# A change to a kernel

A Trainium2 kernel in Tile for eight cores. Each change is traced through the code before it is run; then its result is given, and at the end why.

## The inputs

From the reference program:

~~~python
kernel_name = 'mk_audio_tower_d2_tok_audfeat512_r4_1dc763'
~~~

The reference program's inputs, by name, type and shape, before any split over the cores:

~~~text
x: bfloat16 [64, 256, 64]
L0_tok_weight: bfloat16 [128, 192]
L0_tok_bias: bfloat16 [1, 128]
L0_attn_W_v: bfloat16 [128, 128]
L0_attn_W_theta: bfloat16 [128, 128]
L0_ffn_Wq: bfloat16 [1024, 128]
L0_ffn_bq: bfloat16 [1024]
L0_ffn_keys: bfloat16 [8, 2, 128, 64]
L0_ffn_w_down_embed: bfloat16 [16384, 128]
L0_ffn_w_up_embed: bfloat16 [16384, 128]
L1_attn_Wq: bfloat16 [128, 512]
L1_attn_Wk: bfloat16 [128, 512]
L1_attn_Wv: bfloat16 [128, 512]
L1_attn_Wo: bfloat16 [512, 128]
L1_attn_bo: bfloat16 [128]
L1_ffn_attn_w: bfloat16 [128, 1]
L1_ffn_attn_b: bfloat16 [1]
L1_ffn_gate_w: bfloat16 [128, 8]
L1_ffn_gate_b: bfloat16 [8]
L1_ffn_w1: bfloat16 [8, 128, 512]
L1_ffn_b1: bfloat16 [8, 512]
L1_ffn_w2: bfloat16 [8, 512, 128]
L1_ffn_b2: bfloat16 [8, 128]
~~~

## The kernel

This version passes the check below. Parts that the changes do not touch are left out, as marked.

~~~python
import numpy as np
import ml_dtypes
import concourse.bass as bass
import concourse.tile as tile
from concourse import mybir
BF = mybir.dt.bfloat16
F32 = mybir.dt.float32
I32 = mybir.dt.int32
U32 = mybir.dt.uint32
ALU = mybir.AluOpType
ACTF = mybir.ActivationFunctionType
AX = mybir.AxisListType
PSUM = bass.MemoryType.PSUM
DRAM = bass.MemoryType.DRAM
B, S, D = 8, 85, 128
N = B * S
HALF = 4 * S
def input_shard_spec():
    return {"x": (("core_a", "core_b", "hbm"), None, None)}
class K:
    def __init__(self, tc, ins, outs):
        self.tc, self.nc, self.ins, self.outs = tc, tc.nc, ins, outs
    def const(self, arr, dt, name):
        nc = self.nc
        t = self.wp.tile(list(arr.shape), dt, name=name)
        src = nc.inline_tensor(arr, name="c_" + name)
        nc.scalar.dma_start(out=t[:], in_=src[tuple(slice(None) for _ in arr.shape)])
        return t
    def pin(self):
        self.nc.scalar.preload_act_table_set("natural_log_exp_and_others")
    def bankpair(self):
        return self.psX.tile([128, 2, 512], F32, name="px2")
    def bank(self, dt=F32):
        return self.psM.tile([128, 512 if dt == F32 else 1024], dt, name="pm")
    def bankc(self, dt=F32):
        return self.psC.tile([128, 512 if dt == F32 else 1024], dt, name="pc")
    def layernorm(self, h, out, lo, hi):
        nc = self.nc
        n = hi - lo
        hb = self.lp.tile([128, HALF], BF, name="ln_hb")
        nc.scalar.copy(hb[:, 0:n], h[:, lo:hi])
        ps = self.bankpair()
        mp, vp = ps[:, 0, 0:n], ps[:, 1, 0:n]
        nc.tensor.matmul(mp, self.onesd[:], hb[:, 0:n], start=True, stop=True)
        xc = self.lp.tile([128, HALF], F32, name="ln_xc")
        nc.vector.tensor_tensor(out=xc[:, 0:n], in0=h[:, lo:hi], in1=mp, op=ALU.subtract)
        yield
        nc.scalar.activation(out=hb[:, 0:n], in_=xc[:, 0:n], func=ACTF.Square)
        nc.tensor.matmul(vp, self.onesd[:], hb[:, 0:n], start=True, stop=True)
        rs = self.lp.tile([128, HALF], F32, name="ln_rs")
        yield
        nc.scalar.activation(out=rs[:, 0:n], in_=vp, func=ACTF.Ln, bias=self.eps[:])
        nc.scalar.activation(out=rs[:, 0:n], in_=rs[:, 0:n], func=ACTF.Exp, scale=-0.5)
        nc.vector.tensor_tensor(out=out[:, lo:hi], in0=xc[:, 0:n], in1=rs[:, 0:n], op=ALU.mult)
    def run(self):
        tc, nc, ins = self.tc, self.nc, self.ins
        from contextlib import ExitStack
        with ExitStack() as es:
            P = lambda **k: es.enter_context(tc.tile_pool(**k))
            T = dict(reuse_waits="tile")
            self.wp = P(name="w", bufs=1)
            self.dp = P(name="dram", bufs=1, space=DRAM)
            self.lp = P(name="lnp", bufs=2, **T)
            self.ip = P(name="gidx", bufs=1, **T)
            self.gp = P(name="g", bufs=4, **T)
            self.gt2 = P(name="g2", bufs=2, **T)
            with ExitStack() as ds:
                D = lambda **k: ds.enter_context(tc.tile_pool(**k))
                self.pw = D(name="pw", bufs=1, **T)
                self.sp = D(name="ps", bufs=2, **T)
                with (tc.tile_pool(name="fw", bufs=1, **T) as self.fw, tc.tile_pool(name="fs", bufs=2, **T) as self.fs,
                      tc.tile_pool(name="wdn", bufs=4, **T) as self.wdp, tc.tile_pool(name="il", bufs=3, **T) as self.ilp, ExitStack() as pst):
# ... lines 73 to 75 left out
                    for _ in zip(self.front(0), self.front(1)):
                        pass
                    self.peer_weights()
                    self.build_tables()
# ... lines 80 to 84 left out
            with tc.tile_pool(name="bw", bufs=1, **T) as self.bw, tc.tile_pool(name="bs", bufs=4, **T) as self.sp, ExitStack() as pst:
                self.psum(pst, "b", 2, 2, 2)
                self.load_back()
                with tc.manual_schedule(engines={mybir.EngineType.PE, mybir.EngineType.Activation, mybir.EngineType.DVE}):
# ... lines 89 to 91 left out
                    for _ in self.experts(a0, a1):
                        pass
                    for _ in self.back(b0, b1):
                        pass
                    for _ in self.experts(b0, b1):
                        pass
    def drive(self, gen):
        for cost in gen:
            self.clock += cost
            if cost:
                self.step()
    def step(self):
        live = []
        for c in self.live:
            if next(c, None) is not None:
                live.append(c)
        self.live = live
        if self.gchunks and self.gpos <= self.clock and not self.live:
            self.start_chunk()
    def start_chunk(self):
        c = self.gather_chunk(*self.gchunks.pop(0))
        next(c)
        self.live.append(c)
        self.gpos += 7.8
    def flush(self, n):
        while self.gchunks and self.gchunks[0][0] < n:
            self.clock = max(self.clock, self.gpos)
            self.step()
        while self.live:
            self.step()
    def psum(self, stack, tag, x, m, c):
        for n, b in (("psX", x), ("psM", m), ("psC", c)):
            setattr(self, n, stack.enter_context(self.tc.tile_pool(name=n + tag, bufs=b, space=PSUM, reuse_waits="tile")))
    def setup(self):
        tc, nc, ins, wp = self.tc, self.nc, self.ins, self.wp
        bf = ml_dtypes.bfloat16
        self.pin()
        self.xt = [self.fw.tile([S, 4, 192], BF, name="xt%d" % k) for k in range(2)]
        for k in (1, 0):
            nc.sync.dma_start(out=self.xt[k][:], in_=ins["x"][4 * k:4 * k + 4, 0:255, :].rearrange("b (n t) d -> n b (t d)", t=3))
        self.tw = self.fw.tile([128, 192], BF, name="tw")
        nc.scalar.dma_start(out=self.tw[:], in_=ins["L0_tok_weight"][:, :])
        self.identb = self.const(np.eye(128).astype(bf), BF, "identb")
        self.wv0 = self.fw.tile([128, 2, 128], BF, name="wv0")
        nc.scalar.dma_start(out=self.wv0[:, 0, :], in_=ins["L0_attn_W_theta"][:, :])
        nc.scalar.dma_start(out=self.wv0[:, 1, :], in_=ins["L0_attn_W_v"][:, :])
        self.tb = self.fw.tile([1, 128], BF, name="tb")
        nc.scalar.dma_start(out=self.tb[:], in_=ins["L0_tok_bias"][:, :])
        self.onesd = wp.tile([128, 128], BF, name="onesd")
        nc.vector.memset(self.onesd[:], 1.0 / 128)
        self.ones = wp.tile([128, HALF], BF, name="ones")
        nc.vector.memset(self.ones[:], 1.0)
        self.eps = wp.tile([128, 1], F32, name="eps")
        nc.vector.memset(self.eps[:], 1e-5)
        self.keys = self.fw.tile([128, 16, 64], BF, name="keys")
        nc.sync.dma_start(out=self.keys[:], in_=ins["L0_ffn_keys"].rearrange("h c e f -> e (h c) f"))
        self.pwq = self.fw.tile([128, 8, 128], BF, name="pwq")
        nc.sync.dma_start(out=self.pwq[:], in_=ins["L0_ffn_Wq"].rearrange("(h p) d -> p h d", p=128))
        self.pbq = self.fw.tile([8, 128], BF, name="pbq")
        nc.scalar.dma_start(out=self.pbq[:], in_=ins["L0_ffn_bq"].rearrange("(h p) -> h p", p=128))
        self.codes = wp.tile([128, 128], I32, name="codes")
        nc.gpsimd.iota(self.codes[:], [[1, 128]], base=0, channel_multiplier=0)
        self.identf = self.const(np.eye(128).astype(np.float32), F32, "identf")
        self.wdn, self.wu = [], self.pw.tile([128, 128, 128], BF, name="wu")
        wd = ins["L0_ffn_w_down_embed"].rearrange("(i j) d -> i j d", j=128)
        wu = ins["L0_ffn_w_up_embed"].rearrange("(i j) d -> i j d", j=128)
        for c in range(8):
            js = slice(c * 16, c * 16 + 16)
            nc.sync.dma_start(out=self.wu[:, js, :], in_=wu[:, js, :])
            t = self.wdp.tile([128, 16, 128], BF, name="wdn")
            nc.sync.dma_start(out=t[:], in_=wd[:, js, :])
            self.wdn.append(t)
        self.table = self.dp.tile([16384, 256], BF, name="table")
        self.iota = self.pw.tile([128, 128, CP], BF, name="iota")
        nc.gpsimd.iota(self.iota[:], [[1, 128], [0, CP]], base=0, channel_multiplier=0, allow_small_or_imprecise_dtypes=True)
    def load_back(self):
        nc, ins, wp = self.nc, self.ins, self.bw
        bf = ml_dtypes.bfloat16
        def row(name, n, src):
            t = wp.tile([1, n], BF, name=name)
            nc.sync.dma_start(out=t[:], in_=src)
            return t
        one = lambda ap: ap.rearrange("(a b) -> a b", a=1)
        self.aw = []
        for k in "qkv":
            t = wp.tile([128, 512], BF, name="aw" + k)
            nc.sync.dma_start(out=t[:], in_=ins["L1_attn_W" + k][:, :])
            self.aw.append(t)
        self.awo = wp.tile([128, 4, 128], BF, name="awo")
# ... lines 181 to 192 left out
        self.fgw = wp.tile([128, 8], BF, name="fgw")
        nc.sync.dma_start(out=self.fgw[:], in_=ins["L1_ffn_gate_w"][:, :])
        bb = wp.tile([40, 128], BF, name="bb")
        nc.sync.dma_start(out=bb[0:32, :], in_=ins["L1_ffn_b1"].rearrange("e (c p) -> (e c) p", p=128))
        nc.sync.dma_start(out=bb[32:40, :], in_=ins["L1_ffn_b2"][:, :])
        self.w1 = wp.tile([128, 8, 512], BF, name="w1")
        nc.sync.dma_start(out=self.w1[:], in_=ins["L1_ffn_w1"].rearrange("e d h -> d e h"))
        self.w2 = wp.tile([128, 32, 128], BF, name="w2")
        nc.sync.dma_start(out=self.w2[:], in_=ins["L1_ffn_w2"].rearrange("e (c p) o -> p (e c) o", p=128))
        pt = self.bank(BF)
        nc.tensor.transpose(pt[:, 0:40], bb[:], self.identb[0:40, 0:40])
        self.b12 = wp.tile([128, 40], F32, name="b12")
# ... lines 205 to 207 left out
        self.awb = wp.tile([128, 128], BF, name="awb")
        nc.vector.tensor_copy(out=self.awb[:], in_=pa[:, 0:128])
        self.fabr = wp.tile([1, 128], BF, name="fabr")
        nc.vector.tensor_copy(out=self.fabr[:], in_=self.fab[:].to_broadcast([1, 128]))
        nc.tensor.matmul(pa[:, 128:136], self.ones[0:1, 0:128], self.fgb[:], start=True, stop=True)
        self.gbb = wp.tile([128, 8], F32, name="gbb")
        nc.vector.tensor_copy(out=self.gbb[:], in_=pa[:, 128:136])
        self.xn1 = wp.tile([128, N], BF, name="xn1")
        self.xn2 = wp.tile([128, N], BF, name="xn2")
        self.gates = wp.tile([128, 8, 8], F32, name="gates")
    def front_weights(self):
        nc = self.nc
        self.wt1 = self.fw.tile([128, 128], BF, name="wt1")
        self.wt2 = self.fw.tile([64, 128], BF, name="wt2")
        self.wtv = self.fw.tile([128, 256], BF, name="wtv")
        pt = self.bank(BF)
# ... lines 224 to 230 left out
        self.h = self.wp.tile([128, N], F32, name="h")
        self.q = self.wp.tile([128, N], BF, name="q")
        self.xn0 = self.fw.tile([128, N], BF, name="xn0")
        self.onesS = self.fw.tile([S, S], BF, name="onesS")
        nc.vector.memset(self.onesS[:], 1.0 / S)
    def front(self, hf):
        nc, sp = self.nc, self.fs
# ... lines 238 to 244 left out
        s1 = sp.tile([128, 4, S], BF, name="s1")
        s2 = sp.tile([64, 4, S], BF, name="s2")
# ... lines 247 to 254 left out
        for _ in self.layernorm(h, xn, lo, hi):
            yield
        tv = sp.tile([S, 4, 256], BF, name="tv")
        pv = self.bankpair()
        for j in range(4):
            b = hf * 4 + j
            nc.tensor.matmul(pv[0:S, j // 2, (j % 2) * 256:(j % 2) * 256 + 256], xn[:, b * S:b * S + S], self.wtv[:], start=True, stop=True)
        nc.scalar.copy(tv[:, 0:2, :], pv[0:S, 0, :].rearrange("p (a b) -> p a b", a=2))
        nc.vector.tensor_copy(out=tv[:, 2:4, :], in_=pv[0:S, 1, :].rearrange("p (a b) -> p a b", a=2))
        yield
        pk = self.bank()
        for j in range(4):
            nc.tensor.matmul(pk[:, j * 128:j * 128 + 128], tv[:, j, 0:128], tv[:, j, 128:256], start=True, stop=True)
        kv = sp.tile([128, 4, 128], BF, name="kv")
        nc.scalar.mul(kv[:], pk[:].rearrange("p (a b) -> p a b", a=4), 1.0 / (S * float(np.sqrt(128.0))))
        po = self.bankc()
        for j in range(4):
            b = hf * 4 + j
            o = po[:, j * S:j * S + S]
            nc.tensor.matmul(o, tv[:, j, 128:256], self.onesS[:], start=True, stop=False)
            nc.tensor.matmul(o, kv[:, j, :], xn[:, b * S:b * S + S], start=False, stop=True)
        nc.vector.tensor_tensor(out=h[:, lo:hi], in0=h[:, lo:hi], in1=po[:, 0:HALF], op=ALU.add)
        yield
        for _ in self.layernorm(h, q, lo, hi):
            yield
        yield
    def peer_weights(self):
        nc, wp = self.nc, self.wp
        kt = self.fw.tile([128, 8, 128], BF, name="kt")
        pt = self.bankc(BF)
        for hh in range(8):
            nc.tensor.transpose(pt[:, hh * 128:(hh + 1) * 128], self.keys[:, 2 * hh:2 * hh + 2, :].rearrange("e c f -> e (c f)"), self.identb[:])
        nc.vector.tensor_copy(out=kt[:], in_=pt[:].rearrange("p (a b) -> p a b", a=8))
        pb = self.bank(BF)
        nc.tensor.transpose(pb[:, 0:8], self.pbq[:], self.identb[0:8, 0:8])
        bq = self.fw.tile([128, 8], BF, name="bqT")
        nc.vector.tensor_copy(out=bq[:], in_=pb[:, 0:8])
        M = self.pw.tile([128, 8, 2, 128], BF, name="M")
        bias = self.pw.tile([1, 8, 2, 128], BF, name="bias")
        for g in range(2):
            pm = self.bankpair()
            for j in range(4):
                hh = g * 4 + j
                for c in range(2):
                    pr = slice(c * 64, c * 64 + 64)
                    nc.tensor.matmul(pm[:, c, j * 128:(j + 1) * 128], self.pwq[pr, hh, :], kt[pr, hh, :], start=True, stop=True)
            src = pm[:].rearrange("p c (a b) -> p a c b", a=4)
            nc.scalar.copy(M[:, g * 4:g * 4 + 4, 0, :], src[:, :, 0, :])
            nc.vector.tensor_copy(out=M[:, g * 4:g * 4 + 4, 1, :], in_=src[:, :, 1, :])
        for g in range(2):
            pm = self.bankpair()
            for j in range(4):
                hh = g * 4 + j
                for c in range(2):
                    pr = slice(c * 64, c * 64 + 64)
                    nc.tensor.matmul(pm[0:1, c, j * 128:(j + 1) * 128], bq[pr, hh:hh + 1], kt[pr, hh, :], start=True, stop=True)
            nc.scalar.copy(bias[:, g * 4:g * 4 + 4, :, :], pm[0:1].rearrange("p c (a b) -> p a c b", a=4))
        self.M, self.bias = M, bias
    def build_tables(self):
        nc = self.nc
        tv = self.table[:, :].rearrange("(i j) (s d) -> i j s d", j=128, s=2)
        self.wdT = self.pw.tile([128, 128, 128], BF, name="wdT")
        for c in range(8):
            js = slice(c * 16, c * 16 + 16)
            il = self.ilp.tile([128, 16, 2, 128], BF, name="il")
# ... lines 320 to 322 left out
            for k in range(2):
# ... lines 324 to 326 left out
                dst = self.wdT[:, c * 16 + k * 8:c * 16 + k * 8 + 8, :]
                nc.scalar.copy(dst, pt[:].rearrange("p (a b) -> p a b", b=128))
    def route(self, n0, T, ex):
        nc, sp = self.nc, self.sp
        Mf = self.M[:].rearrange("d h c e -> d (h c e)")
        bf = self.bias[:].rearrange("d h c e -> d (h c e)")
        v = sp.tile([128, 8, 2, 8], F32, name="v16")
        for j in range(4):
            if j % 2 == 0:
                pp = self.bankpair()
            ps = pp[:, j % 2, :]
            nc.tensor.matmul(ps[0:T, :], self.q[:, n0:n0 + T], Mf[:, j * 512:(j + 1) * 512], start=True, stop=False)
            nc.tensor.matmul(ps[0:T, :], self.ones[0:1, 0:T], bf[:, j * 512:(j + 1) * 512], start=False, stop=True)
            sc = sp.tile([128, 4, 128], I32, name="sc")
            nc.vector.scalar_tensor_tensor(out=sc[0:T], in0=ps[0:T, :].bitcast(I32).rearrange("p (a b) -> p a b", a=4), scalar=-128, in1=self.codes[0:T].unsqueeze(1).to_broadcast([T, 4, 128]), op0=ALU.bitwise_and, op1=ALU.bitwise_or)
            for g in range(4):
                nc.vector.max(out=v[0:T, j * 2 + g // 2, g % 2, :], in_=sc[0:T, g, :].bitcast(F32))
        c1 = sp.tile([128, 8, 8], I32, name="c1")
        c2 = sp.tile([128, 8, 8], I32, name="c2")
        nc.vector.tensor_scalar(out=c1[0:T], in0=v[0:T, :, 0, :].bitcast(I32), scalar1=127, scalar2=7, op0=ALU.bitwise_and, op1=ALU.logical_shift_left)
        nc.vector.tensor_scalar(out=c2[0:T], in0=v[0:T, :, 1, :].bitcast(I32), scalar1=127, scalar2=None, op0=ALU.bitwise_and)
        sm = sp.tile([128, 8, 20], F32, name="sm")
        cc = sp.tile([128, 8, 20], I32, name="cc")
        for (a0, na, nb, o) in ((0, 1, 8, 0), (1, 1, 4, 8), (2, 2, 2, 12), (4, 4, 1, 16)):
            shp = [T, 8, na, nb]
            def bc(ap_a, ap_b):
                return ap_a.unsqueeze(3).to_broadcast(shp), ap_b.unsqueeze(2).to_broadcast(shp)
            if na == 1:
                A = lambda t: t.to_broadcast([T, 8, nb])
                sa, sb = v[0:T, :, 0, a0:a0 + 1].to_broadcast([T, 8, nb]), v[0:T, :, 1, 0:nb]
                ca, cb = c1[0:T, :, a0:a0 + 1].to_broadcast([T, 8, nb]), c2[0:T, :, 0:nb]
                so, co = sm[0:T, :, o:o + nb], cc[0:T, :, o:o + nb]
            elif nb == 1:
                sa, sb = v[0:T, :, 0, a0:a0 + na], v[0:T, :, 1, 0:1].to_broadcast([T, 8, na])
                ca, cb = c1[0:T, :, a0:a0 + na], c2[0:T, :, 0:1].to_broadcast([T, 8, na])
                so, co = sm[0:T, :, o:o + na], cc[0:T, :, o:o + na]
            else:
                sa, sb = bc(v[0:T, :, 0, a0:a0 + na], v[0:T, :, 1, 0:nb])
                ca, cb = bc(c1[0:T, :, a0:a0 + na], c2[0:T, :, 0:nb])
                so = sm[0:T, :, o:o + 4].rearrange("p h (a b) -> p h a b", a=na)
                co = cc[0:T, :, o:o + 4].rearrange("p h (a b) -> p h a b", a=na)
            nc.vector.tensor_tensor(out=so, in0=sa, in1=sb, op=ALU.add)
            nc.vector.tensor_tensor(out=co, in0=ca, in1=cb, op=ALU.bitwise_or)
        nc.vector.scalar_tensor_tensor(out=sm[0:T].bitcast(I32), in0=sm[0:T].bitcast(I32), scalar=-16384, in1=cc[0:T], op0=ALU.bitwise_and, op1=ALU.bitwise_or)
        top = sp.tile([128, 8, 8], F32, name="top")
        for hh in range(8):
            nc.vector.max(out=top[0:T, hh, :], in_=sm[0:T, hh, :])
        code = self.ip.tile([128, 8, 8], I32, name="code%d" % n0)
        nc.vector.tensor_scalar(out=code[0:T], in0=top[0:T].bitcast(I32), scalar1=16383, scalar2=None, op0=ALU.bitwise_and)
        nc.vector.tensor_scalar(out=top[0:T].bitcast(I32), in0=top[0:T].bitcast(I32), scalar1=-16384, scalar2=8192, op0=ALU.bitwise_and, op1=ALU.bitwise_or)
        nc.vector.tensor_tensor(out=ex[0:T], in0=top[0:T], in1=top[0:T, :, 0:1].to_broadcast([T, 8, 8]), op=ALU.subtract)
        return code
    def soft(self, name):
        nc = self.nc
        ex = self.ip.tile([128, 3, 8, 8], F32, name="ex" + name)
        nc.gpsimd.memset(ex[:], 0.0)
        return ex
    def softmax(self, ex):
        nc = self.nc
        nc.scalar.activation(out=ex[:], in_=ex[:], func=ACTF.Exp)
        es = self.sp.tile([128, 3, 8], F32, name="es")
        nc.vector.tensor_reduce(out=es[:], in_=ex[:], axis=AX.X, op=ALU.add)
        nc.vector.reciprocal(out=es[:], in_=es[:])
        wt = self.sp.tile([128, 3, 64], BF, name="wt")
        nc.vector.tensor_tensor(out=wt[:].rearrange("p r (h k) -> p r h k", h=8), in0=ex[:], in1=es[:].unsqueeze(3).to_broadcast([128, 3, 8, 8]), op=ALU.mult)
        return wt
    def gather_idx(self, n0, T, code):
        nc, sp = self.nc, self.sp
        P = T // 2
        cw = sp.tile([128, 64], F32, name="cw")
        nc.vector.tensor_copy(out=cw[0:T, :].rearrange("p (h k) -> p h k", h=8), in_=code[0:T])
        pt = self.bank()
        nc.tensor.transpose(pt[0:64, 0:T], cw[0:T, :], self.identf[0:T, 0:T])
        idx = self.ip.tile([128, 64], U32, name="idx%d" % n0)
        pv = pt[0:64, 0:T].rearrange("p (a t) -> p a t", t=2)
        for t in range(2):
            nc.vector.tensor_copy(out=idx[t * 64:t * 64 + 64, 0:P], in_=pv[:, :, t])
        return idx
    def gather_wm(self, n0, T, wt, idx):
        nc, sp = self.nc, self.sp
        P = T // 2
        wm = self.ip.tile([128, 64, 2], BF, name="wm%d" % n0)
        nc.vector.memset(wm[:], 0.0)
        pt = self.bank(BF)
        nc.tensor.transpose(pt[0:64, 0:T], wt[0:T, :], self.identb[0:T, 0:T])
        pv = pt[0:64, 0:T].rearrange("p (a t) -> p a t", t=2)
        for t in range(2):
            nc.vector.tensor_copy(out=wm[t * 64:t * 64 + 64, 0:P, t], in_=pv[:, :, t])
        return [(n0 + 2 * c0, min(CH, P - c0), idx, wm, c0) for c0 in range(0, P, CH)]
    def gather_chunk(self, n0, n, idx, wm, c0):
        nc = self.nc
        g = self.gp.tile([128, CH, 256], BF, name="g")
        for j in range(n):
            nc.gpsimd.indirect_dma_start(out=g[:, j, :], out_offset=None, in_=self.table[:, :], in_offset=bass.IndirectOffsetOnAxis(ap=idx[:, c0 + j:c0 + j + 1], axis=0))
        pg = self.bank(BF)
        for j in range(n):
            nc.tensor.transpose(pg[:, j * 128:(j + 1) * 128], g[:, j, 0:128], self.identb[:])
        gt = self.gt2.tile([128, CH, 128], BF, name="gt")
        nc.scalar.copy(gt[:, 0:n, :], pg[:, 0:n * 128].rearrange("p (a b) -> p a b", b=128))
        yield 1
        pxo = self.bank()
        px, po = pxo[:, 0:2 * n], pxo[:, 32:32 + 2 * n]
        for j in range(n):
            nc.tensor.matmul(px[:, 2 * j:2 * j + 2], gt[:, j, :], self.q[:, n0 + 2 * j:n0 + 2 * j + 2], start=True, stop=True)
        ge = self.gt2.tile([128, 2 * CH], BF, name="ge")
        if self.in_back:
            x = self.gt2.tile([128, 2 * CH], F32, name="gex")
            u = self.gt2.tile([128, 2 * CH], F32, name="geu")
            x, u = x[:, 0:2 * n], u[:, 0:2 * n]
            nc.vector.tensor_copy(out=x, in_=px)
            nc.vector.tensor_tensor(out=u, in0=x, in1=x, op=ALU.mult)
            nc.vector.tensor_scalar(out=u, in0=u, scalar1=0.044715, scalar2=1.0, op0=ALU.mult, op1=ALU.add)
            nc.vector.tensor_tensor(out=u, in0=u, in1=x, op=ALU.mult)
            nc.scalar.activation(out=u, in_=u, func=ACTF.Exp, scale=-2.0 * float(np.sqrt(2.0 / np.pi)))
            nc.vector.tensor_scalar(out=u, in0=u, scalar1=1.0, scalar2=None, op0=ALU.add)
            nc.vector.reciprocal(out=u, in_=u)
            nc.vector.tensor_tensor(out=ge[:, 0:2 * n], in0=u, in1=x, op=ALU.mult)
        else:
            nc.scalar.activation(out=ge[:, 0:2 * n], in_=px, func=ACTF.Gelu_apprx_tanh)
        V = self.gt2.tile([128, 2 * CH], BF, name="V")
        nc.vector.tensor_tensor(out=V[:, 0:2 * n], in0=ge[:, 0:2 * n], in1=wm[:, c0:c0 + n, :].rearrange("p a t -> p (a t)"), op=ALU.mult)
        yield 1
        for j in range(n):
            nc.tensor.matmul(po[:, 2 * j:2 * j + 2], g[:, j, 128:256], V[:, 2 * j:2 * j + 2], start=True, stop=True)
        hv = self.h[:, n0:n0 + 2 * n]
        nc.vector.tensor_tensor(out=hv, in0=hv, in1=po, op=ALU.add)
    def dense_ij(self, n0, T, code):
        nc, sp = self.nc, self.sp
        P = T // 2
        ij = sp.tile([128, 2, 64], I32, name="ij")
        cf = code[0:T].rearrange("p h k -> p (h k)")
        nc.vector.tensor_scalar(out=ij[0:T, 0, :], in0=cf, scalar1=7, scalar2=None, op0=ALU.logical_shift_right)
        nc.vector.tensor_scalar(out=ij[0:T, 1, :], in0=cf, scalar1=127, scalar2=None, op0=ALU.bitwise_and)
        cw = sp.tile([128, 2, 64], BF, name="cwb")
        nc.vector.tensor_copy(out=cw[0:T], in_=ij[0:T])
        pt = self.bank(BF)
        nc.tensor.transpose(pt[:, 0:T], cw[0:T].rearrange("p a b -> p (a b)"), self.identb[0:T, 0:T])
        ijw = self.ip.tile([128, 3, 64], BF, name="ijw%d" % n0)
        for k in range(2):
            pv = pt[k * 64:k * 64 + 64, 0:T].rearrange("p (a t) -> p a t", t=2)
            for t in range(2):
                nc.vector.tensor_copy(out=ijw[t * 64:t * 64 + 64, k, 0:P], in_=pv[:, :, t])
        return ijw
    def dense_w(self, T, wt, ijw):
        nc = self.nc
        P = T // 2
        pt = self.bank(BF)
        nc.tensor.transpose(pt[0:64, 0:T], wt[0:T, :], self.identb[0:T, 0:T])
        pv = pt[0:64, 0:T].rearrange("p (a t) -> p a t", t=2)
        for t in range(2):
            nc.vector.tensor_copy(out=ijw[t * 64:t * 64 + 64, 2, 0:P], in_=pv[:, :, t])
    def dense_x(self, n0, T, gx):
        nc = self.nc
        for j0 in range(0, 128, 8):
            ps = self.bankpair()
            for j in range(8):
                nc.tensor.matmul(ps[:, j // 4, (j % 4) * T:(j % 4 + 1) * T], self.wdT[:, j0 + j, :], self.q[:, n0:n0 + T], start=True, stop=True)
            nc.scalar.activation(out=gx[:, 0:T, j0:j0 + 8].rearrange("p n (a j) -> p a j n", a=2), in_=ps[:, :, 0:4 * T].rearrange("p a (j n) -> p a j n", n=T), func=ACTF.Gelu_apprx_tanh)
            yield 1
    def onehot(self, k, c0):
        nc = self.nc
        cn = min(CP, DT[k][1] // 2 - c0)
        A = self.op.tile([128, 128, CP], BF, name="ohA")
        Bm = self.op.tile([128, 128, CP], BF, name="ohB")
        bc = lambda m: self.ijw[k][:, m, c0:c0 + cn].unsqueeze(1).to_broadcast([128, 128, cn])
        io = self.iota[:, :, 0:cn]
        self.AB = A, Bm
        nc.vector.tensor_tensor(out=A[:, :, 0:cn], in0=io, in1=bc(0), op=ALU.is_equal)
        yield
        nc.vector.tensor_tensor(out=A[:, :, 0:cn], in0=A[:, :, 0:cn], in1=bc(2), op=ALU.mult)
        yield
        nc.vector.tensor_tensor(out=Bm[:, :, 0:cn], in0=io, in1=bc(1), op=ALU.is_equal)
    def g_matmul(self, k, c0, g0, n, AB):
        A, Bm = AB
        pg = self.bankpair()
        for j in range(n):
            for t in range(2):
                pr = slice(t * 64, t * 64 + 64)
                self.nc.tensor.matmul(pg[:, t, j * 128:(j + 1) * 128], A[pr, :, g0 + j], Bm[pr, :, g0 + j], start=True, stop=True)
        return pg
    def g_apply(self, pg, k, c0, g0, n, direct):
        nc = self.nc
        src = pg[:, :, 0:n * 128].rearrange("p t (j e) -> p j t e", e=128)
        r0 = 2 * (c0 + g0)
        gv = self.gx[k][:, r0:r0 + 2 * n, :]
        if direct:
            gq = gv.rearrange("p (j t) e -> p j t e", t=2)
            nc.vector.tensor_tensor(out=gq, in0=src, in1=gq, op=ALU.mult)
        else:
            gs = self.op.tile([128, 8, 128], BF, name="gs")
            nc.scalar.copy(gs[:, 0:2 * n, :].rearrange("p (j t) e -> p j t e", t=2), src)
            nc.vector.tensor_tensor(out=gv, in0=gs[:, 0:2 * n, :], in1=gv, op=ALU.mult)
    def up(self, k):
        nc = self.nc
        n0, T = DT[k]
        po = self.bankc()
        for j in range(128):
            nc.tensor.matmul(po[:, 0:T], self.wu[:, j, :], self.gx[k][:, 0:T, j], start=(j == 0), stop=(j == 127))
            if j % 8 == 7:
                yield 1
        nc.vector.tensor_tensor(out=self.h[:, n0:n0 + T], in0=self.h[:, n0:n0 + T], in1=po[:, 0:T], op=ALU.add)
    def dense(self):
        nc, tc = self.nc, self.tc
        self.in_back = False
        self.gchunks, self.live = [], []
        self.clock, self.gpos = 0.0, 0.0
        self.gx = gx = [self.gxp.tile([128, 114, 128], BF, name="gx") for _ in DT[:2]]
        xg = [self.dense_x(*DT[k], gx[k]) for k in range(2)]
        def xs(k, n):
            for _ in range(n):
                next(xg[k], None)
        exg, exd = self.soft("g"), self.soft("d")
        idx = []
        for k, t in enumerate(GT):
            code = self.route(*t, exg[:, k])
            idx.append(self.gather_idx(*t, code))
            xs(0, 5)
        wt = self.softmax(exg)
        for k, t in enumerate(GT):
            self.gchunks += self.gather_wm(*t, wt[:, k, :], idx[k])
        xs(0, 16)
        ijw = self.ijw = []
        for k, t in enumerate(DT):
            code = self.route(*t, exd[:, k])
            ijw.append(self.dense_ij(*t, code))
            for _ in self.gather_chunk(*self.gchunks.pop(0)):
                pass
            xs(1, 5)
        wt = self.softmax(exd)
        for k, t in enumerate(DT):
            self.dense_w(t[1], wt[:, k, :], ijw[k])
        xs(1, 16)
        self.clock = self.gpos = 0.0
        E = mybir.EngineType
        with tc.manual_schedule(engines={E.PE, E.Activation, E.DVE}):
            chunks = [(k, c0) for k, t in enumerate(DT) for c0 in range(0, t[1] // 2, CP)]
            for _ in self.onehot(*chunks[0]):
                pass
            AB = {chunks[0]: self.AB}
            groups = []
            for ci, (k, c0) in enumerate(chunks):
                cn = min(CP, DT[k][1] // 2 - c0)
                groups += [(ci, k, c0, g0, min(4, cn - g0)) for g0 in range(0, cn, 4)]
            oh, ohk = None, None
            ups, x2 = [], None
            pg = self.g_matmul(*groups[0][1:], AB[chunks[0]])
            for i, (ci, k, c0, g0, n) in enumerate(groups):
                if g0 == 0:
                    if oh is not None:
                        for _ in oh:
                            pass
                    oh = None
                    if ci + 1 < len(chunks):
                        oh, ohk = self.onehot(*chunks[ci + 1]), chunks[ci + 1]
                        next(oh)
                        AB[ohk] = self.AB
                last = i + 1 == len(groups) or groups[i + 1][0] != ci
                if last and oh is not None:
                    for _ in oh:
                        pass
                    oh = None
                self.g_apply(pg, k, c0, g0, n, i % 4 == 3)
                if i + 1 < len(groups):
                    nx = groups[i + 1]
                    pg = self.g_matmul(*nx[1:], AB[chunks[nx[0]]])
                if oh is not None:
                    next(oh, None)
                for _ in range(2 if i % 15 == 14 else 1):
                    if ups and next(ups[0], None) is None:
                        ups.pop(0)
                    if x2 is not None:
                        next(x2, None)
                if i + 1 == len(groups) or groups[i + 1][1] != k:
                    for u in ups:
                        for _ in u:
                            pass
                    ups = [self.up(k)]
                    x2 = None
                    if k == 0:
                        gx.append(gx[0])
                        x2 = self.dense_x(*DT[2], gx[0])
                self.clock += 1.75
                self.step()
            for u in ups:
                for _ in u:
                    pass
            while self.live:
                self.live = [c for c in self.live if next(c, None) is not None]
        self.in_back = True
    def back(self, b0, b1):
# ... lines 617 to 621 left out
        for _ in self.layernorm(self.h, xn, lo, hi):
            pass
        yield 3.0
        ek = self.sp.tile([128, 4, HALF], BF, name="ek")
        at = self.sp.tile([128, 4, HALF], BF, name="at")
# ... lines 627 to 633 left out
        live = []
        tick = 0
        while todo or live:
            if tick % 2 == 0 and todo:
                c = todo.pop(0)
                live.append([0, self.attn_seq(c * S, c * S - lo, ek, at)])
            for e in sorted(live, key=lambda e: (1, 4, 6, 7, 2, 3, 5, 0).index(e[0])):
                next(e[1])
                e[0] += 1
            live = [e for e in live if e[0] < 8]
            tick += 1
            yield 1.3
        po = self.bankc()
        for c in range(4):
            nc.tensor.matmul(po[:, 0:n], self.awo[:, c, :], at[:, c, 0:n], start=(c == 0), stop=False)
        nc.tensor.matmul(po[:, 0:n], self.abo[:], self.ones[0:1, 0:n], start=False, stop=True)
        nc.vector.tensor_tensor(out=self.h[:, lo:hi], in0=po[:, 0:n], in1=self.h[:, lo:hi], op=ALU.add)
        yield 1.0
        self.gate(b0, b1)
        yield 8.0
    def attn_seq(self, c0, l0, ek, at):
        nc, sp = self.nc, self.sp
        xs = self.xn1[:, c0:c0 + S]
        ls = slice(l0, l0 + S)
        pqv = self.bankpair()
        nc.tensor.matmul(pqv[0:S, 0, :], xs, self.aw[0][:], start=True, stop=True)
        nc.tensor.matmul(pqv[0:S, 1, :], xs, self.aw[2][:], start=True, stop=True)
        va = sp.tile([S, 8, 65], BF, name="va")
        nc.vector.memset(va[:, :, 64:65], 1.0)
        nc.scalar.copy(va[:, :, 0:64], pqv[0:S, 1, :].rearrange("p (h e) -> p h e", h=8))
        pq = pqv[0:S, 0, :].rearrange("p (h e) -> p h e", h=8)
        qm = sp.tile([S, 8], F32, name="qm")
        nc.vector.tensor_reduce(out=qm[:], in_=pq, axis=AX.X, op=ALU.max)
        yield 1
        qs = sp.tile([S, 8, 64], F32, name="qs")
        nc.vector.tensor_tensor(out=qs[:], in0=pq, in1=qm[:].unsqueeze(2).to_broadcast([S, 8, 64]), op=ALU.subtract)
        qe = sp.tile([S, 8, 64], BF, name="qe")
        nc.scalar.activation(out=qe[:], in_=qs[:], func=ACTF.Exp)
        yield 1
        pt = self.bank(BF)
        for c in range(4):
            nc.tensor.transpose(pt[:, c * 86:c * 86 + S], qe[:, 2 * c:2 * c + 2, :].rearrange("p a b -> p (a b)"), self.identb[0:S, 0:S])
        qt = sp.tile([128, 4, S], BF, name="qt")
        nc.scalar.copy(qt[:], pt[:, 0:344].rearrange("p (c n) -> p c n", c=4)[:, :, 0:S])
        yield 1
        sT = sp.tile([S, 2, 4, S], BF, name="sT")
        pss = self.bankpair()
        for c in range(4):
            for a in range(2):
                pr = slice(a * 64, a * 64 + 64)
                nc.tensor.matmul(pss[0:S, a, c * S:(c + 1) * S], ek[pr, c, ls], qt[pr, c, :], start=True, stop=True)
        yield 1
        for a in range(2):
            nc.vector.tensor_tensor(out=sT[:, a], in0=pss[0:S, a, 0:4 * S].rearrange("m (c n) -> m c n", c=4), in1=self.mask[:].unsqueeze(1).to_broadcast([S, 4, S]), op=ALU.mult)
        yield 1
        pn = self.bankpair()
        for c in range(4):
# ... lines 691 to 694 left out
        z = sp.tile([S, 2, 4], F32, name="qz")
        nc.scalar.mul(z[:], pn[0:S, 0, 264:272].rearrange("p (g h) -> p g h", g=2), 8e-3)
        nv = pn[0:S, :, 0:260].rearrange("p g (h e) -> p g h e", h=4)
        rr = sp.tile([S, 2, 4], F32, name="rr")
        nc.vector.tensor_tensor(out=rr[:], in0=nv[:, :, :, 64], in1=z[:], op=ALU.max)
        nc.vector.reciprocal(out=rr[:], in_=rr[:])
        ao = sp.tile([S, 8, 64], BF, name="ao")
# ... lines 702 to 708 left out
    def gate(self, b0, b1):
        nc, sp = self.nc, self.sp
# ... lines 711 to 713 left out
        for _ in self.layernorm(self.h, xn, lo, hi):
            pass
        PB = 32 * nb
        ps = self.bankpair()
# ... lines 718 to 726 left out
        m = sp.tile([128, 1], F32, name="fm")
        nc.vector.tensor_reduce(out=m[0:PB], in_=a, axis=AX.X, op=ALU.max)
        nc.vector.tensor_scalar(out=m[0:PB], in0=m[0:PB], scalar1=-1.0, scalar2=None, op0=ALU.mult)
        ea = sp.tile([128, S], F32, name="fea")
        nc.scalar.activation(out=ea[0:PB], in_=a, func=ACTF.Exp, bias=m[0:PB])
        gs = sp.tile([S, 4, 9], F32, name="gsm")
        nc.vector.memset(gs[:], 1.0)
        nc.vector.tensor_copy(out=gs[:, 0:nb, 0:8], in_=gt)
        pt = self.bank()
        nc.tensor.transpose(pt[0:S, 0:PB], ea[0:PB], self.identf[0:PB, 0:PB])
        aT = sp.tile([S, 4, 128], F32, name="faT")
# ... lines 738 to 740 left out
        z = sp.tile([128, 4], F32, name="fz")
        z = z[:, 0:nb]
        gl = sp.tile([128, 4, 8], F32, name="fgl")
# ... lines 744 to 748 left out
        t8 = sp.tile([128, 4, 8], F32, name="t8")
        for b in range(nb):
            nc.vector.max(out=t8[:, b, :], in_=gl[:, b, :])
        ge = sp.tile([128, 4, 8], F32, name="fge")
# ... lines 753 to 755 left out
        mk = sp.tile([128, 4, 8], F32, name="mk")
# ... lines 757 to 760 left out
        z2 = sp.tile([128, 4], F32, name="fz2")
# ... lines 762 to 766 left out
    def experts(self, b0, b1):
        nc, sp = self.nc, self.sp
        lo, hi = b0 * S, b1 * S
        n, nb = hi - lo, b1 - b0
        xs = self.xn2[:, lo:hi]
        prev = None
        def finish(e, p2):
            eo = sp.tile([128, HALF], F32, name="eo")
            nc.scalar.activation(out=eo[:, 0:n], in_=p2[:, 0:n], func=ACTF.Gelu, bias=self.b12[:, 32 + e:33 + e])
            for b in range(nb):
                bs = slice(b * S, b * S + S)
                hs = slice(lo + b * S, lo + b * S + S)
                nc.vector.scalar_tensor_tensor(out=self.h[:, hs], in0=eo[:, bs], scalar=self.gates[:, b0 + b, e:e + 1], in1=self.h[:, hs], op0=ALU.mult, op1=ALU.add)
        def first(e, c2):
            ps = self.bankpair()
            for a in range(2):
                c = c2 * 2 + a
                nc.tensor.matmul(ps[:, a, 0:n], self.w1[:, e, c * 128:(c + 1) * 128], xs, start=True, stop=True)
            return ps
        units = [(e, c2) for e in range(8) for c2 in range(2)]
        pend = first(*units[0])
        for u, (e, c2) in enumerate(units):
            if c2 == 0:
                ht = sp.tile([128, 4, HALF], BF, name="ht")
# ... lines 791 to 806 left out
        hb = sp.tile([128, HALF], BF, name="hb")
        nc.vector.tensor_copy(out=hb[:, 0:n], in_=self.h[:, lo:hi])
        pt = self.bank(BF)
# ... lines 810 to 812 left out
        mine = self.bw.tile([128, f * 128], BF, name="mine%d" % b0)
        every = self.bw.tile([128, 8, f * 128], BF, name="every%d" % b0)
# ... lines 815 to 823 left out
CP, CH = 12, 8
DT = [(0, 114), (114, 114), (228, 112)]
GT = [(340, 114), (454, 114), (568, 112)]
GROUPS = [(0, 4), (4, 8)]
def kernel(tc, ins, outs):
    K(tc, ins, outs).run()
~~~

## The check

Each version is built for the chip and then run in the instruction-level simulator with its race detector on. The run must end, and the outputs must be finite and agree with the reference within bounds. A version can fail by a data race, a semaphore race, a deadlock, NaN or inf, wrong values, a read of memory that it has not written, or a refusal by the build. The simulator fills memory that was never written with NaN and refuses most reads of bytes that still belong to an earlier tile. Tile gives a tile its slot at its first write; tiles of one tag take their slots in the order in which the code first writes them, while other ready work may be reordered; a deadlock over slots is found when the kernel is built.

## Change 1, to the kernel above

~~~diff
--- before.py
+++ after.py
@@ -32,6 +32,8 @@
         return self.psX.tile([128, 2, 512], F32, name="px2")
     def bank(self, dt=F32):
         return self.psM.tile([128, 512 if dt == F32 else 1024], dt, name="pm")
+    def scratch(self, dt=F32):
+        return self.psX.tile([128, 1024 if dt == F32 else 2048], dt, name="px2")
     def bankc(self, dt=F32):
         return self.psC.tile([128, 512 if dt == F32 else 1024], dt, name="pc")
     def layernorm(self, h, out, lo, hi):
@@ -334,13 +336,17 @@
         for j in range(4):
             if j % 2 == 0:
                 pp = self.bankpair()
+                for jj in (j, j + 1):
+                    o = pp[0:T, jj % 2, :]
+                    nc.tensor.matmul(o, self.q[:, n0:n0 + T], Mf[:, jj * 512:(jj + 1) * 512], start=True, stop=False)
+                    nc.tensor.matmul(o, self.ones[0:1, 0:T], bf[:, jj * 512:(jj + 1) * 512], start=False, stop=True)
+            yield 1
             ps = pp[:, j % 2, :]
-            nc.tensor.matmul(ps[0:T, :], self.q[:, n0:n0 + T], Mf[:, j * 512:(j + 1) * 512], start=True, stop=False)
-            nc.tensor.matmul(ps[0:T, :], self.ones[0:1, 0:T], bf[:, j * 512:(j + 1) * 512], start=False, stop=True)
             sc = sp.tile([128, 4, 128], I32, name="sc")
             nc.vector.scalar_tensor_tensor(out=sc[0:T], in0=ps[0:T, :].bitcast(I32).rearrange("p (a b) -> p a b", a=4), scalar=-128, in1=self.codes[0:T].unsqueeze(1).to_broadcast([T, 4, 128]), op0=ALU.bitwise_and, op1=ALU.bitwise_or)
             for g in range(4):
                 nc.vector.max(out=v[0:T, j * 2 + g // 2, g % 2, :], in_=sc[0:T, g, :].bitcast(F32))
+        yield 1
         c1 = sp.tile([128, 8, 8], I32, name="c1")
         c2 = sp.tile([128, 8, 8], I32, name="c2")
         nc.vector.tensor_scalar(out=c1[0:T], in0=v[0:T, :, 0, :].bitcast(I32), scalar1=127, scalar2=7, op0=ALU.bitwise_and, op1=ALU.logical_shift_left)
@@ -368,6 +374,7 @@
             nc.vector.tensor_tensor(out=so, in0=sa, in1=sb, op=ALU.add)
             nc.vector.tensor_tensor(out=co, in0=ca, in1=cb, op=ALU.bitwise_or)
         nc.vector.scalar_tensor_tensor(out=sm[0:T].bitcast(I32), in0=sm[0:T].bitcast(I32), scalar=-16384, in1=cc[0:T], op0=ALU.bitwise_and, op1=ALU.bitwise_or)
+        yield 1
         top = sp.tile([128, 8, 8], F32, name="top")
         for hh in range(8):
             nc.vector.max(out=top[0:T, hh, :], in_=sm[0:T, hh, :])
@@ -375,27 +382,27 @@
         nc.vector.tensor_scalar(out=code[0:T], in0=top[0:T].bitcast(I32), scalar1=16383, scalar2=None, op0=ALU.bitwise_and)
         nc.vector.tensor_scalar(out=top[0:T].bitcast(I32), in0=top[0:T].bitcast(I32), scalar1=-16384, scalar2=8192, op0=ALU.bitwise_and, op1=ALU.bitwise_or)
         nc.vector.tensor_tensor(out=ex[0:T], in0=top[0:T], in1=top[0:T, :, 0:1].to_broadcast([T, 8, 8]), op=ALU.subtract)
-        return code
-    def soft(self, name):
-        nc = self.nc
-        ex = self.ip.tile([128, 3, 8, 8], F32, name="ex" + name)
+        self.code = code
+    def soft(self, name, n):
+        nc = self.nc
+        ex = self.ip.tile([128, n, 8, 8], F32, name="ex" + name)
         nc.gpsimd.memset(ex[:], 0.0)
         return ex
-    def softmax(self, ex):
+    def softmax(self, ex, n):
         nc = self.nc
         nc.scalar.activation(out=ex[:], in_=ex[:], func=ACTF.Exp)
-        es = self.sp.tile([128, 3, 8], F32, name="es")
+        es = self.sp.tile([128, n, 8], F32, name="es%d" % n)
         nc.vector.tensor_reduce(out=es[:], in_=ex[:], axis=AX.X, op=ALU.add)
         nc.vector.reciprocal(out=es[:], in_=es[:])
-        wt = self.sp.tile([128, 3, 64], BF, name="wt")
-        nc.vector.tensor_tensor(out=wt[:].rearrange("p r (h k) -> p r h k", h=8), in0=ex[:], in1=es[:].unsqueeze(3).to_broadcast([128, 3, 8, 8]), op=ALU.mult)
+        wt = self.sp.tile([128, n, 64], BF, name="wt%d" % n)
+        nc.vector.tensor_tensor(out=wt[:].rearrange("p r (h k) -> p r h k", h=8), in0=ex[:], in1=es[:].unsqueeze(3).to_broadcast([128, n, 8, 8]), op=ALU.mult)
         return wt
     def gather_idx(self, n0, T, code):
         nc, sp = self.nc, self.sp
         P = T // 2
         cw = sp.tile([128, 64], F32, name="cw")
         nc.vector.tensor_copy(out=cw[0:T, :].rearrange("p (h k) -> p h k", h=8), in_=code[0:T])
-        pt = self.bank()
+        pt = self.scratch()
         nc.tensor.transpose(pt[0:64, 0:T], cw[0:T, :], self.identf[0:T, 0:T])
         idx = self.ip.tile([128, 64], U32, name="idx%d" % n0)
         pv = pt[0:64, 0:T].rearrange("p (a t) -> p a t", t=2)
@@ -407,7 +414,7 @@
         P = T // 2
         wm = self.ip.tile([128, 64, 2], BF, name="wm%d" % n0)
         nc.vector.memset(wm[:], 0.0)
-        pt = self.bank(BF)
+        pt = self.scratch(BF)
         nc.tensor.transpose(pt[0:64, 0:T], wt[0:T, :], self.identb[0:T, 0:T])
         pv = pt[0:64, 0:T].rearrange("p (a t) -> p a t", t=2)
         for t in range(2):
@@ -443,6 +450,7 @@
             nc.vector.tensor_tensor(out=ge[:, 0:2 * n], in0=u, in1=x, op=ALU.mult)
         else:
             nc.scalar.activation(out=ge[:, 0:2 * n], in_=px, func=ACTF.Gelu_apprx_tanh)
+        yield 1
         V = self.gt2.tile([128, 2 * CH], BF, name="V")
         nc.vector.tensor_tensor(out=V[:, 0:2 * n], in0=ge[:, 0:2 * n], in1=wm[:, c0:c0 + n, :].rearrange("p a t -> p (a t)"), op=ALU.mult)
         yield 1
@@ -504,18 +512,19 @@
                 pr = slice(t * 64, t * 64 + 64)
                 self.nc.tensor.matmul(pg[:, t, j * 128:(j + 1) * 128], A[pr, :, g0 + j], Bm[pr, :, g0 + j], start=True, stop=True)
         return pg
-    def g_apply(self, pg, k, c0, g0, n, direct):
-        nc = self.nc
+    def g_evac(self, pg, n, direct):
         src = pg[:, :, 0:n * 128].rearrange("p t (j e) -> p j t e", e=128)
+        if direct:
+            return src
+        gs = self.op.tile([128, 8, 128], BF, name="gs")
+        self.nc.scalar.copy(gs[:, 0:2 * n, :].rearrange("p (j t) e -> p j t e", t=2), src)
+        return gs[:, 0:2 * n, :]
+    def g_apply(self, src, k, c0, g0, n, direct):
         r0 = 2 * (c0 + g0)
         gv = self.gx[k][:, r0:r0 + 2 * n, :]
         if direct:
-            gq = gv.rearrange("p (j t) e -> p j t e", t=2)
-            nc.vector.tensor_tensor(out=gq, in0=src, in1=gq, op=ALU.mult)
-        else:
-            gs = self.op.tile([128, 8, 128], BF, name="gs")
-            nc.scalar.copy(gs[:, 0:2 * n, :].rearrange("p (j t) e -> p j t e", t=2), src)
-            nc.vector.tensor_tensor(out=gv, in0=gs[:, 0:2 * n, :], in1=gv, op=ALU.mult)
+            gv = gv.rearrange("p (j t) e -> p j t e", t=2)
+        self.nc.vector.tensor_tensor(out=gv, in0=src, in1=gv, op=ALU.mult)
     def up(self, k):
         nc = self.nc
         n0, T = DT[k]
@@ -525,6 +534,18 @@
             if j % 8 == 7:
                 yield 1
         nc.vector.tensor_tensor(out=self.h[:, n0:n0 + T], in0=self.h[:, n0:n0 + T], in1=po[:, 0:T], op=ALU.add)
+    def late_routes(self):
+        ex = self.soft("l", 2)
+        idx = []
+        for m, t in enumerate(GT[1:]):
+            yield from self.route(*t, ex[:, m])
+            idx.append(self.gather_idx(*t, self.code))
+            yield 1
+        wt = self.softmax(ex, 2)
+        yield 1
+        for m, t in enumerate(GT[1:]):
+            self.gchunks += self.gather_wm(*t, wt[:, m, :], idx[m])
+            yield 1
     def dense(self):
         nc, tc = self.nc, self.tc
         self.in_back = False
@@ -535,28 +556,23 @@
         def xs(k, n):
             for _ in range(n):
                 next(xg[k], None)
-        exg, exd = self.soft("g"), self.soft("d")
-        idx = []
-        for k, t in enumerate(GT):
-            code = self.route(*t, exg[:, k])
-            idx.append(self.gather_idx(*t, code))
-            xs(0, 5)
-        wt = self.softmax(exg)
-        for k, t in enumerate(GT):
-            self.gchunks += self.gather_wm(*t, wt[:, k, :], idx[k])
-        xs(0, 16)
+        ex = self.soft("e", 4)
+        for _ in self.route(*GT[0], ex[:, 3]):
+            pass
+        idx = self.gather_idx(*GT[0], self.code)
         ijw = self.ijw = []
         for k, t in enumerate(DT):
-            code = self.route(*t, exd[:, k])
-            ijw.append(self.dense_ij(*t, code))
-            for _ in self.gather_chunk(*self.gchunks.pop(0)):
-                pass
-            xs(1, 5)
-        wt = self.softmax(exd)
-        for k, t in enumerate(DT):
-            self.dense_w(t[1], wt[:, k, :], ijw[k])
+            for _ in self.route(*t, ex[:, k]):
+                xs(0, 1)
+            ijw.append(self.dense_ij(*t, self.code))
+        wt = self.softmax(ex, 4)
+        self.dense_w(DT[0][1], wt[:, 0, :], ijw[0])
+        self.gchunks += self.gather_wm(*GT[0], wt[:, 3, :], idx)
+        for k in (1, 2):
+            self.dense_w(DT[k][1], wt[:, k, :], ijw[k])
+        xs(0, 16)
         xs(1, 16)
-        self.clock = self.gpos = 0.0
+        late = self.late_routes()
         E = mybir.EngineType
         with tc.manual_schedule(engines={E.PE, E.Activation, E.DVE}):
             chunks = [(k, c0) for k, t in enumerate(DT) for c0 in range(0, t[1] // 2, CP)]
@@ -568,7 +584,7 @@
                 cn = min(CP, DT[k][1] // 2 - c0)
                 groups += [(ci, k, c0, g0, min(4, cn - g0)) for g0 in range(0, cn, 4)]
             oh, ohk = None, None
-            ups, x2 = [], None
+            ups, x2, prev = [], None, None
             pg = self.g_matmul(*groups[0][1:], AB[chunks[0]])
             for i, (ci, k, c0, g0, n) in enumerate(groups):
                 if g0 == 0:
@@ -580,12 +596,16 @@
                         oh, ohk = self.onehot(*chunks[ci + 1]), chunks[ci + 1]
                         next(oh)
                         AB[ohk] = self.AB
+                direct = x2 is not None and i % 3 == 2
+                src = self.g_evac(pg, n, direct)
+                if prev is not None:
+                    self.g_apply(*prev)
+                prev = (src, k, c0, g0, n, direct)
                 last = i + 1 == len(groups) or groups[i + 1][0] != ci
                 if last and oh is not None:
                     for _ in oh:
                         pass
                     oh = None
-                self.g_apply(pg, k, c0, g0, n, i % 4 == 3)
                 if i + 1 < len(groups):
                     nx = groups[i + 1]
                     pg = self.g_matmul(*nx[1:], AB[chunks[nx[0]]])
@@ -597,6 +617,8 @@
                     if x2 is not None:
                         next(x2, None)
                 if i + 1 == len(groups) or groups[i + 1][1] != k:
+                    self.g_apply(*prev)
+                    prev = None
                     for u in ups:
                         for _ in u:
                             pass
@@ -605,6 +627,8 @@
                     if k == 0:
                         gx.append(gx[0])
                         x2 = self.dense_x(*DT[2], gx[0])
+                if next(late, None) is not None:
+                    self.clock += 1.0
                 self.clock += 1.75
                 self.step()
             for u in ups:
~~~

### Trace

1. Hunks in order.
 - `scratch`: tile of tag "px2" in psX, 1024 F32 or 2048 BF columns.
 - `route`: becomes a generator; both halves of a bankpair are filled before a yield; further yields follow; result goes to `self.code`.
 - `soft`/`softmax`: width n; new tags es2, es4, wt2, wt4.
 - `gather_idx`/`gather_wm`: PSUM tile moves from psM to psX.
 - `gather_chunk`: one more yield before V.
 - `g_evac`/`g_apply`: split, with apply one group late through `prev`.
 - `late_routes`: GT[1:] routed inside the manual schedule.
 - `dense`: preamble routes GT[0] and DT only; `direct` needs x2.

2. Scratch size: 1024·4 = 2048·2 = 4096 bytes, equal to [128,2,512] F32, so the slot does not grow. The transposes write `pt[0:64, 0:T]`, T ≤ 114: 456 bytes in F32, 228 in BF, inside the first bank. F32 data goes with identf and BF with identb, so output dtype follows input. The readers are VectorE, which may read PSUM.

3. Route data. At j=0, jj runs 0,1 into banks 0,1 of pp; at j=2, jj runs 2,3. `ps = pp[:, j % 2, :]` reads the matching half. Each half gets start=True then a closing matmul before the next half opens, and the halves are separate banks, so no first matmul clears another group's bits (the Trainium skill's PSUM page gives the zero region as one bank). All 512-column weight slices are used once.

4. Is every generator driven? Preamble: `for _ in self.route(*GT[0], ex[:, 3])` and the DT loop exhaust it; 6 yields × 3 give 18 calls of `xs(0,1)`, beyond 16 steps, which `next(..., None)` absorbs. `self.code` is set in the last piece and used immediately by `dense_ij` or `gather_idx`. In late_routes `yield from` is followed directly by `gather_idx`; gather_chunk never assigns code.

5. Softmax indices: ex has 4 slots, DT in 0..2, GT[0] in 3; the late one has 2. The memset fills rows past T with zero, so nothing unwritten is exponentiated. `wt[:, 3, :]` goes to GT[0]. ex totals 1024+512 bytes against 2·768 before: equal. es and wt grow slightly. VectorE broadcast shapes use n. The names ex, code, idx and wm are distinct per bufs=1 tag.

6. Late timing by hand. Each tile costs 6 yields plus one: 14; softmax makes 15, the two gather_wm 16 and 17. So `late` ends about i=17. DT[0] has 57 pairs: chunks 12,12,12,12,9, giving 15 groups; the totals are 15+15+14 = 44. x2 is created at i=14. So pp of the late routes (i=0..13) never coexists with x2.

7. Does a held pp starve pg? At i=0 pp takes a slot and pg_1 holds another; at i=1 `g_evac(pg_1)` frees pg_1 before pg_2 is written. The new pp at i=2 comes after VectorE's two `sc` reads, which precede it in the code and need nothing later. Two slots suffice here.

8. Direct stage with x2: at i=17, pg_17 stays until the apply at i=18; pg_18 is written, then dense_x takes a bankpair. That is three at once. With two slots dense_x would wait for pg_17's apply, which VectorE runs after the chunk's V at i=17 if that one is due; V needs the PE matmuls behind dense_x, a cycle. With three slots dense_x has its own, released by its ScalarE activation. The dense psum call is in the omitted part of run, so the count is not visible. Three pairs take 6 of 8 banks, leaving one each for psM and psC.

9. Would psM with one bank work? In the loop its only users are now the chunk's pg, freed by `nc.scalar.copy(gt...`, then pxo, held over the yields to the final add; `start_chunk` requires `not self.live`. Late transposes no longer touch psM. psC has only `up`, exhausted before the next. So that layout is consistent with the printed lines.

10. Deferred gs: gs_i is read after gs_{i+1} is written in the code, so two gs slots are needed for the copy into gs_{i+1} not to wait for that read. gs shares pool `op` with ohA, and onehot for the next chunk writes its A while the current A still feeds matmuls, so op likely has at least two slots. That closes it.

11. Does the apply reach gx before `up`? At i=14 prev holds group 14; `self.g_apply(*prev); prev = None` precedes `ups = [self.up(k)]`. Group 15 starts with prev None. `up(0)` step s reads columns 8s..8s+7, then x2 overwrites those. x2 runs i=15..29, with two calls at i=29: 16 steps, complete before `x2 = None`. Tile orders the overwrite. For the direct form both src and gv are p j t e; otherwise both are [128, 2n, 128]; only one input is in PSUM.

12. Chunks: GT[0] supplies 8 chunks. A chunk now takes start plus three steps, so about five run by i=16, before GT[1], GT[2] are appended; n0 stays ascending for `flush`. GT starts at 340, the second half of tokens. idx and wm live in `ip`, outside the dense pools, so back may still read them. `self.live` is drained before `in_back`. Dropping the clock reset is harmless: the preamble calls neither step nor start_chunk, so both remain 0.0. In back, pxo of one chunk holds one of two psM banks a step longer; the printed attn_seq frees its transposed bank within a step. Lines of back, gate and attn_seq are partly left out.

13. Softmax Exp falls between Gelu activations: a different table set. The Trainium skill's ScalarE page says the back end puts a load before each activation needing one, so this costs time only.

14. Weighing: no wrong index, unwritten byte or illegal operand appears. The riskiest access is the delayed direct read of pg beside pg_{i+1} and dense_x in psX; `direct = x2 is not None and i % 3 == 2` keeps it clear of late pp, and three slots would carry it. The unseen slot count leaves a deadlock as the main alternative. Forecast: it should pass.

Verdict before the run: it passes the check (chance of passing: 80 in 100).

### Result

The version passed the check.

## Why change 1 passed

A near version deadlocked:

~~~text
concourse.bass_interp.DeadlockException: Deadlock detected!
Tile g_1958 (needed by I-1961, InstDMACopy from kernel.py::425) is waiting for a slot of tag 'g' (without tag= or offset=, a tile's tag is its name) of pool 'g' (bufs=4); all of that tag's slots are held by g_1426, g_1566, g_1688, g_1814.
Tile pm_1552 (needed by I-1553, InstMatmult from kernel.py::404) is waiting for a slot of tag 'pm' (without tag= or offset=, a tile's tag is its name) of pool 'psMd' (bufs=1); all of that tag's slots are held by pm_1481.
If the tiles on a line above must be live at the same time, raise bufs= for their tag or give some of them another tag.
[cut]
~~~

From that version to this one:

~~~diff
--- before.py
+++ after.py
@@ -33,4 +33,6 @@
     def bank(self, dt=F32):
         return self.psM.tile([128, 512 if dt == F32 else 1024], dt, name="pm")
+    def scratch(self, dt=F32):
+        return self.psX.tile([128, 1024 if dt == F32 else 2048], dt, name="px2")
     def bankc(self, dt=F32):
         return self.psC.tile([128, 512 if dt == F32 else 1024], dt, name="pc")
@@ -401,5 +403,5 @@
         cw = sp.tile([128, 64], F32, name="cw")
         nc.vector.tensor_copy(out=cw[0:T, :].rearrange("p (h k) -> p h k", h=8), in_=code[0:T])
-        pt = self.bank()
+        pt = self.scratch()
         nc.tensor.transpose(pt[0:64, 0:T], cw[0:T, :], self.identf[0:T, 0:T])
         idx = self.ip.tile([128, 64], U32, name="idx%d" % n0)
@@ -413,5 +415,5 @@
         wm = self.ip.tile([128, 64, 2], BF, name="wm%d" % n0)
         nc.vector.memset(wm[:], 0.0)
-        pt = self.bank(BF)
+        pt = self.scratch(BF)
         nc.tensor.transpose(pt[0:64, 0:T], wt[0:T, :], self.identb[0:T, 0:T])
         pv = pt[0:64, 0:T].rearrange("p (a t) -> p a t", t=2)
~~~

The place where it could most easily have broken is psM, which the message shows as pool `psMd` with `bufs=1`. Inside the manual schedule a gather chunk takes the one "pm" slot for `pxo = self.bank()` and holds it across the yields, now one more, until `op=ALU.add` reads `po`.

`late` is advanced in each loop trip just before `self.step()`, so `gather_idx` and `gather_wm` write their transposes while a chunk may own that slot. The order of PE, Activation and DVE is fixed there. A transpose that waits for "pm" therefore stands on PE ahead of the chunk's last matmuls, and the add that lets the slot go needs their result.

`pt = self.scratch()` and `pt = self.scratch(BF)` keep it right. They put the transposes in tag "px2" of psX. Of the tiles written there before them, only the next group's `pg` waits for a read that stands later in the code; the others' reads are already issued.

The near version differs only there. Its message has `pm_1552`, needed by matmult I-1553, waiting while `pm_1481` holds the only slot. The four held "g" slots are likely the consequence: later chunks' gathers queue behind chunks that cannot finish. Line 404 in the message is, by the second hunk's header, the transpose in `gather_idx`. The holder `pm_1481` is not named by a line, but a chunk's `pxo` is the only "pm" tile in the loop whose release needs PE work that stands after that transpose. The rule, that a tile waits for a free slot of its tag, comes from the message.

On a chip. No chip run of this version is shown, and a pass in the simulator leaves that open.

The trace in hindsight. The forecast was right. Step 9 decided it: "Late transposes no longer touch psM", with `pxo` named as held over the yields. Step 8 reached the one-slot layout by arithmetic, supposing three pairs in psX, and the near version's message confirms `bufs=1` for psM.

Step 6 holds: the two tiles give 2·(6+1) = 14 yields, softmax 15, the first `gather_wm` 16, the second 17, and `pp` of the routes falls within i=0..13. Steps 6 and 14 speak of `pp` only and do not weigh the `gather_wm` scratch tiles, which fall at i=15 and i=16, when x2 already runs; i=17 is the first direct trip, after them.

Step 8 is false in one reason: "V needs the PE matmuls behind dense_x, a cycle". With the yield added before V, the `px` matmuls that V depends on are issued by `self.step()` one trip earlier, ahead of the `dense_x` of V's own trip, so the cycle it describes for two slots is not there.

Steps 8, 9 and 10 rested on left-out pool sizes. The pass settles that psX suffices in this run.

To carry over. When work is moved into a hand-ordered region, check for each PSUM tile it writes whether that tag's only slot may be held by a tile whose release depends on instructions that come later on the same engine.
